# A change to a kernel

A Trainium2 kernel in raw Bass. Each change is traced through the code before it is run; then its result is given, and at the end why.

## The inputs

From the reference program:

~~~python
kernel_name = 'mk_metaformer_d2_conv_nhwc512_r4_d45907'
~~~

The reference program's inputs, by name, type and shape:

~~~text
x: float32 [8, 24, 24, 128]
L0_conv_wq_w: float32 [16, 128]
L0_conv_wq_b: float32 [16]
L0_conv_wk_w: float32 [16, 128]
L0_conv_wk_b: float32 [16]
L0_conv_wv_w: float32 [16, 128]
L0_conv_wv_b: float32 [16]
L0_conv_out_w: float32 [128, 16]
L0_conv_out_b: float32 [128]
L0_conv_w_bias_table: float32 [24, 24]
L0_ffn_router: float32 [128, 8]
L0_ffn_shared_gate: float32 [128, 64]
L0_ffn_shared_up: float32 [128, 64]
L0_ffn_shared_down: float32 [64, 128]
L0_ffn_W_gate: float32 [8, 128, 64]
L0_ffn_W_up: float32 [8, 128, 64]
L0_ffn_W_down: float32 [8, 64, 128]
L1_conv_Wq: float32 [128, 16]
L1_conv_Wk: float32 [128, 16]
L1_conv_Wv: float32 [128, 128]
L1_conv_gamma: float32 [1]
L1_ffn_switch_w: float32 [16, 128]
L1_ffn_switch_b: float32 [16]
L1_ffn_expert_w: float32 [16, 128, 128]
L1_ffn_expert_b: float32 [16, 128]
~~~

## The kernel

This version passes the check below. Parts that the changes do not touch are left out, as marked.

~~~python
from contextlib import ExitStack
import concourse.bass as bass
from concourse import mybir
F32 = mybir.dt.float32
F32R = mybir.dt.float32r
BF16 = mybir.dt.bfloat16
I32 = mybir.dt.int32
ALU = mybir.AluOpType
ACT = mybir.ActivationFunctionType
AX = mybir.AxisListType
B, S, C = 8, 24, 128
SS = S * S
N = B * SS
P = 128
NT = N // P
# ... lines 16 to 19 left out
NB2 = E2 // 2 + 1
E1 = 16
CAP = int(1.2 * N / E1)
SR = P
SLOTS = E1 * 3 * SR
GT = 9
CH = 3 * P
HALF = SS // 2
NB_SS = -(-SS // P)
EPS_C, EPS_T = 1e-6, 1e-5
K_ID, K_TRI, K_ONE, K_DIAG, K_SEL, K_SGN, K_PRI, K_EB = 0, 128, 256, 384, 480, 992, 994, 1026
K_N = K_EB + 16
K_COLS = K_N + NT
class Steps:
    def __init__(self, eng, sem):
        self.eng, self.sem, self.base, self.n = eng, sem, 0, 0
# ... lines 36 to 46 left out
def metaformer_kernel(nc, A, out):
    ctx = ExitStack()
    with ctx:
        def sb(name, shape, dt=F32):
            return ctx.enter_context(nc.sbuf_tensor(name, shape, dt))
        early, early_sems = ExitStack(), []
        def sem(name):
            early_sems.append(early.enter_context(nc.semaphore(name)))
            return early_sems[-1]
        def sems(name, n=2):
            return [sem(f"{name}{j}") for j in range(n)]
        def late_sem(name):
            return ctx.enter_context(nc.semaphore(name))
        def late_sems(name, n=2):
            return [late_sem(f"{name}{j}") for j in range(n)]
        R = sb("R", [P, NT, C])
        konst = sb("konst", [P, K_COLS])
        ident = konst[:, K_ID:K_ID + P]
        xn = [sb(f"xn{p}", [P, GT, C]) for p in range(2)]
        NG = NT // GT
        st_all = sb("st", [P, NG, GT, 6])
        sm_all = sb("sm", [P, NG, 6, GT])
        rstd_all = sb("rstd", [P, NG, GT])
        st, sm, rstd = ([a[:, g] for g in range(NG)] for a in (st_all, sm_all, rstd_all))
        xTf = [sb(f"xTf{p}", [P, CH]) for p in range(2)]
        wide0 = sb("wide0", [P, 2 * NB_SS * NB_SS * P])
        wide1 = sb("wide1", [P, N], F32R)
        wide2 = sb("wide2", [P, N], F32R)
        neg_half = sb("neg_half", [P, 13])
        psum = [ctx.enter_context(nc.psum_tensor(f"ps{j}", [P, 1024], F32)) for j in range(4)]
        bank = [psum[j // 2][:, (j % 2) * 512:(j % 2) * 512 + 512] for j in range(8)]
        slots = nc.dram_tensor("slots", [2 * SLOTS + N, C], F32, kind="Internal").ap()
# ... lines 79 to 83 left out
        def norm_moments(d, ins, n, p, rows, eps, var_ok, mean=0.5):
            moments(d, ins, st[p][:rows, 0:n, :], sm[p], n, rows, eps, var_ok, mean)
# ... lines 86 to 101 left out
        def norm_rstd(n, p, rows, rstd_ok):
            nc.gpsimd.tensor_tensor(rstd[p][:rows, :n], sm[p][:rows, 5, :n], neg_half[:rows, :n],
                                    ALU.pow).then_inc(rstd_ok, 1)
        def norm_apply(src, n, p, rows, xn_ok):
            for t in range(n):
                ins = nc.vector.tensor_scalar(xn[p][:rows, t, :], src[:, t, :], sm[p][:rows, 4, t:t + 1],
                                              rstd[p][:rows, t:t + 1], ALU.subtract, ALU.mult)
            ins.then_inc(xn_ok, 1)
# ... lines 110 to 116 left out
        gu_w = [sb(f"gu_w{h}", [C, wcol + 2 * C], F32R) for h in range(2)]
        wd = sb("wd", [P, NB2, C])
# ... lines 119 to 125 left out
        W_QK, W_V = wcol, wcol + C
# ... lines 127 to 130 left out
        def lsb(name, shape, dt=F32):
            return local.enter_context(nc.sbuf_tensor(name, shape, dt))
# ... lines 133 to 135 left out
        xall = stage1.enter_context(nc.sbuf_tensor("xall", [G96, B * T96, C], F32))
        NB1 = B * T96
        st1 = stage1.enter_context(nc.sbuf_tensor("st1", [G96, NB1, 6], F32))
# ... lines 139 to 154 left out
        with nc.Block() as block:
            @block.sync
            def _(sp):
                for b in range(B):
                    sp.dma_start(xall[:, T96 * b:T96 * (b + 1), :],
                                 A["x"][b].rearrange("(t r) w c -> (r w) t c", r=4)).then_inc(xa_in[b], 16)
                    if b == 0:
                        sp.dma_start(ident, A["konst"][:, K_ID:K_ID + P]).then_inc(ldi, 16)
                        sp.dma_start(wkvq[:], A["wkvq"]).then_inc(ldw, 16)
                    if b == 2:
                        sp.dma_start(bkvq[:], A["bkvq"].to_broadcast([G96, T96 * 3 * HID])).then_inc(ldb, 16)
                for k in range(4):
                    sp.dma_start(tabT[k * S:(k + 1) * S, :], A["tabT"]).then_inc(ldt, 16)
                sp.dma_start(konst[:, K_ID + P:], A["konst"][:, K_ID + P:]).then_inc(ldk, 16)
                sp.wait_ge(wo0, 1)
                sp.dma_start(wo[0:HID, :], A["woT"]).then_inc(ldo, 16)
                sp.dma_start(wo[32:33, :], A["ob"].rearrange("(o c) -> o c", o=1)).then_inc(ldo, 16)
                sp.dma_start(R[:], A["x"].rearrange("b h w c -> (b h w) c").rearrange(
                    "(t p) c -> p t c", p=P)).then_inc(ldr, 16)
                sp.dma_start(wstage[:], A["wstage"]).then_inc(lds, 16)
            @block.gpsimd
            def _(pool):
# ... lines 177 to 197 left out
            def _(dve):
                d = Steps(dve, dve1)
                def variances(i):
                    for b in (2 * i, 2 * i + 1):
                        dve.wait_ge(xa_in[b], 16)
                        for t in range(T96 * b, T96 * (b + 1)):
                            ins = nc.vector.bn_stats(st1[:, t, :], xall[:, t, :])
# ... lines 205 to 217 left out
                def scale(b):
# ... lines 219 to 239 left out
            def _(pe):
# ... lines 241 to 272 left out
            def _(act):
                def copy1(b):
                    act.wait_ge(xaT_ps, b + 1)
                    if b >= 2:
                        act.wait_ge(kvq_ps, b - 1)
                    nc.scalar.activation(xaT[b % 2].rearrange("c (h n) -> c h n", h=2),
                                         psum[b % 2][:].rearrange("c (h n) -> c h n", h=2)[:, :, :HALF],
                                         ACT.Copy).then_inc(xaT_ok, 1)
                copy1(0)
                act.wait_ge(wc_ps, 1)
                nc.scalar.activation(wc[:], bank[7][:, :3 * HID], ACT.Copy).then_inc(wc_ok, 1)
                for b in range(1, B):
                    copy1(b)
# ... lines 286 to 308 left out
        with nc.Block() as block:
            @block.vector
            def _(dve):
                d = Steps(dve, dve2)
                f = Steps(dve, dve3)
                def stats3(n):
                    dve.wait_ge(tok_ok, n + 1)
                    for t in range(3 * n, 3 * n + 3):
                        ins = nc.vector.bn_stats(st[t // GT][:, t % GT, :], R[:, t, :])
# ... lines 318 to 358 left out
            def _(act):
# ... lines 360 to 379 left out
                for g in range(2):
                    act.wait_ge(nm3, g + 1)
                    for t in range(GT):
                        ins = nc.scalar.activation(xn[g][:, t, :], R[:, GT * g + t, :], ACT.Identity,
# ... lines 384 to 387 left out
            def _(pool):
                nc.gpsimd.memset(ytok[:, :2 * SS], 1.0).then_inc(ones2, 1)
                for g in range(NG):
                    pool.wait_ge(var3, g + 1)
                    norm_rstd(GT, g, P, rs3)
                    if g < 2:
                        pool.wait_ge(rs3, g + 1)
                        nc.gpsimd.tensor_tensor(nmr3[g][:], sm[g][:, 4, :], rstd[g][:], ALU.mult).then_inc(nm3, 1)
            @block.sync
            def _(sp):
# ... lines 398 to 416 left out
            def _(pe):
# ... lines 418 to 441 left out
        BEFORE = 2
        var5, rs5, xn5, dve5, k0 = (late_sem(n) for n in "var5 rs5 xn5 dve5 k0".split())
        V = [sb(f"V{p}", [P, NB_SS, C + 1]) for p in range(2)]
        Q = [sb(f"Q{p}", [97, NB_SS * P], F32R) for p in range(3)]
        K = [sb(f"K{p}", [97, NB_SS * P], F32R) for p in range(3)]
        carry = sb("carry", [P, 2, E1])
        lg2 = sb("lg2", [P, NT, E2])
        mx = [sb(f"mx{p}", [P, NB_SS - 1 + P]) for p in range(2)]
# ... lines 450 to 463 stand in the diff
        TH = NT // 2
        EARLY = TH // TB
# ... lines 466 to 472 stand in the diff
        def wide(c):
            return c[:].unsqueeze(2).to_broadcast([P, TH, E2])
        def first_max(d, v, oh, tmp, m):
            pri = konst[:, K_PRI:K_PRI + E2].unsqueeze(1).to_broadcast([P, TH, E2])
# ... lines 477 to 506 left out
        cB = [pt_tiles[0][:, 0:E2 // 2, 0:CH], pt_tiles[1][:, 0:E2 // 2, P:P + CH]]
# ... lines 508 to 513 left out
        with nc.Block() as block:
            @block.gpsimd
            def _(pool):
                nc.gpsimd.memset(wd[H2:P, NB2 - 1, :], 0.0).then_inc(wz3, 1)
            @block.vector
            def _(dve):
                def apply(g):
                    dve.wait_ge(rs3, g + 1)
                    dve.wait_ge(tr3, 3 * (g - 1))
                    for t in range(GT):
                        ins = nc.vector.tensor_scalar(xn[g % 2][:, t, :], R[:, GT * g + t, :], sm[g][:, 4, t:t + 1],
# ... lines 525 to 554 left out
            def _(act):
                for i in range(TRIPS3):
                    for u in range(6):
                        q, n = u % 2, 3 * i + u // 2
                        act.wait_ge(tr3, 6 * i + u + 1)
                        if n:
                            act.wait_ge(lm3[q], n)
                        nc.scalar.activation(xTf[q][:], bank[CB[u]][:, :CH], ACT.Copy)
                        nc.scalar.activation(xTH[:, slice(CH * (6 * i + u), CH * (6 * i + u + 1))], bank[CB[u]][:, :CH],
                                             ACT.Copy).then_inc(xt3, 1)
                act.wait_ge(sl3, 1)
                nc.scalar.activation(ex8[0], d8[0], ACT.Exp).then_inc(ex3, 1)
            @block.tensor
            def _(pe):
# ... lines 569 to 590 left out
        with nc.Block() as block:
            @block.vector
            def _(dve):
                d = Steps(dve, dve3b)
                d.n = TOP2_STEPS
                choose(d, 1)
                weigh(d, 1)
            @block.sync
            def _(sp):
                for j, (first, end) in enumerate(((0, EARLY), (EARLY, NT // TB))):
                    at = slice(first * TB * P, end * TB * P)
                    sp.wait_ge(cH3, end)
                    sp.dma_start(combine_w[:, at], cT[:, at]).then_inc(cs[j], 16)
                    if j == 0:
                        sp.wait_ge(cs[0], 16)
                        spread(sp, 0)
            @block.scalar
            def _(act):
                def high_weights(first, end):
                    for b in range(first, end):
                        act.wait_ge(cps3, b + 1)
                        nc.scalar.activation(cT[:, b * TB * P:(b + 1) * TB * P], bank[b % 8][:E2, :],
                                             ACT.Copy).then_inc(cH3, 1)
# ... lines 614 to 620 stand in the diff
                for b in range(NT // TB):
                    if b == EARLY:
                        pe.wait_ge(spl3, 2)
                    if b >= 8:
                        pe.wait_ge(cH3, b - 7)
                    for t in range(TB):
# ... lines 627 to 639 stand in the diff
        LAG = 3
        def shared(u):
            return u % NB2 == NB2 - 1
        def pair(u):
            return (NB2 - 1) * (u // NB2) + u % NB2
        def pair_unit(v):
# ... lines 646 to 654 stand in the diff
                firsts += [(Q[q][:, SS:], 0.0) for q in range(3)]
                firsts += [(V[p][64:P, NB_SS - 1, :C], 0.0) for p in range(2)]
                firsts += [(V[p][:, :, C:C + 1], 1.0) for p in range(2)] + [(carry[:], 0.0)]
                firsts += [(mx[p][:], 0.0) for p in range(2)] + [(nomax[:], 0.0)]
                firsts += [(pt_tiles[p][64:P, NB_SS - 1, :], 0.0) for p in range(2)]
                firsts += [(pt_tiles[0][:, :, SS:], 0.0), (pt_tiles[1][:, :, :P - SS % P], 0.0)]
                for u in range(UNITS):
                    if shared(u):
                        continue
                    v, c = pair(u), u // NB2
                    pool.wait_ge(cin[c % 2], 32 * (c // 2 + 1))
# ... lines 666 to 686 stand in the diff
                    sp.wait_ge(t_ok, (NB2 - 1) * (c - 1))
                    spread(sp, c)
                sp.wait_ge(z4, 1)
                for c in range(4, CHUNKS):
                    sp.wait_ge(t_ok, (NB2 - 1) * (c - 1))
                    spread(sp, c)
                    for k in range(4 * (c - 4), min(4 * (c - 3), SLOTS // (SR * 12))):
                        sp.dma_start(slots[k * SR * 12:(k + 1) * SR * 12, :].rearrange("(p t) c -> p t c", t=12),
                                     zrow[:SR]).then_inc(zf4, 16)
# ... lines 696 to 705 stand in the diff
                    return nc.tensor.matmul(o, gu_w[1][:, w], xTH[:, at], start=False, stop=True)
                def feed(u):
                    c, k = divmod(u, NB2)
                    tokens = slice(CH * c, CH * (c + 1))
                    if u >= 2:
                        pe.wait_ge(s_ok, u - 1)
                        if shared(u - 2):
                            pe.wait_ge(h_ok, u - 1)
# ... lines 714 to 729 stand in the diff
                        pe.wait_ge(R_ok, c)
                    for t in range(3):
                        last = nc.tensor.transpose(bank[7][:, t * P:(t + 1) * P], y4[c % 2][:, t * P:(t + 1) * P], ident)
                    last.then_inc(zt, 1)
                pe.wait_ge(wz3, 1)
                for u in range(UNITS + LAG):
                    if u < UNITS:
                        feed(u)
                    if u >= LAG:
                        down(u - LAG)
# ... lines 740 to 748 stand in the diff
                        if shared(u - 2):
                            act.wait_ge(h_ok, u - 1)
                        else:
                            act.wait_ge(t_ok, pair(u - 2) + 1)
                    r = rows(u)
                    nc.scalar.activation(s4[u % 2][:r], bank[u % 2][:r, :CH], ACT.Silu).then_inc(s_ok, 1)
                def channels(c):
                    act.wait_ge(dn, NB2 * (c + 1))
                    if c >= 2:
                        act.wait_ge(zt, c - 1)
                    nc.scalar.activation(y4[c % 2], bank[5 + c % 2][:, :CH], ACT.Copy).then_inc(yS, 1)
                silu(0)
# ... lines 761 to 771 stand in the diff
                    if shared(u):
                        dve.wait_ge(s_ok, u + 1)
                        nc.vector.tensor_tensor(h4[u % 3][:H2], bank[u % 2][H2:P, :CH], s4[u % 2][:H2], ALU.mult).then_inc(h_ok, 1)
# ... lines 775 to 827 stand in the diff
        ones = lsb("ones", [P, P], BF16)
        oh = [lsb(f"oh{p}", [P, GT, E1], BF16) for p in range(2)]
        lg = [lsb(f"lg{p}", [P, GT, E1]) for p in range(2)]
        lx = [lsb(f"lx{p}", [P, GT, E1]) for p in range(2)]
# ... lines 832 to 843 stand in the diff
        early.close()
        NBANK = 4
# ... lines 846 to 861 left out
        def adds_by(j):
            k, q = STEPS[j]
# ... lines 864 to 871 stand in the diff
        ye = [spare[:, e * CH:(e + 1) * CH].rearrange("p (t c) -> p t c", c=C) for e in range(NYE)]
        dense_w = lsb("dense_w", [P, GT, E1])
        drop_w = lsb("drop_w", [P, GT])
        wT = lsb("wT", [E1, GT * P])
# ... lines 876 to 888 left out
        rows_in = slots[0:SLOTS, :].rearrange("(e p t) c -> e p t c", e=E1, t=3)
# ... lines 890 to 899 left out
        def tiles(g):
            return slice(GT * g, GT * (g + 1))
        def ahead(n):
            g, chunks = ((n + 3) // 2, (0, 1)) if n % 2 else ((n + 2) // 2, (2,))
            return (g, chunks) if 0 <= g < NG else (None, ())
# ... lines 905 to 925 left out
        def per_expert(c, n=GT):
            return c.unsqueeze(2).to_broadcast([P, n, E1])
# ... lines 928 to 933 stand in the diff
                    pool.wait_ge(xn5, g - 1)
                    norm_rstd(GT, p, P, rs5)
                    pool.wait_ge(rs5, g + 1)
                    pool.wait_ge(t_ps, 3 * (g - 1))
                    for t in range(GT):
                        ins = nc.gpsimd.tensor_scalar(xn[p][:, t, :], R[:, GT * g + t, :], sm[p][:, 4, t:t + 1],
# ... lines 940 to 948 left out
                def rstd6(g):
# ... lines 950 to 952 left out
                    pool.wait_ge(rs6, 2 * g + 1)
                    nc.gpsimd.tensor_tensor(nmr[p][:], sm[p][:, 4, :], rstd[p][:], ALU.mult).then_inc(rs6, 1)
                def rstd_tail(g):
                    n, at = group_size(g), slice(GROUP[g][0] - FIRST2, GROUP[g][1] - FIRST2)
                    pool.wait_ge(var6, g + 1)
# ... lines 958 to 963 stand in the diff
                rstd_tail(2)
                scatter(1, range(0, SPLIT))
# ... lines 966 to 974 left out
                        bass.IndirectOffsetOnAxis(gidx[:, t:t + 1], 0)).then_inc(ga8[t // 3], 16)
            @block.sync
# ... lines 977 to 990 stand in the diff
                sp.wait_ge(sc6[1], 16 * GT)
# ... lines 992 to 998 stand in the diff
                def put_part(part):
                    at = slice(3 * part, 3 * part + 3)
                    sp.wait_ge(r8, part + 1)
                    sp.dma_start(out_t[:, at, :], R[:, at, :]).then_inc(o8, 16)
# ... lines 1003 to 1007 left out
                for part in range(5, ROUTED * 3):
                    put_part(part)
                sp.wait_ge(o8, 16 * (ROUTED * 3 + 2))
            @block.vector
            def _(dve):
# ... lines 1013 to 1022 stand in the diff
                    if k == 0 and n >= 2:
                        dve.wait_ge(mT, n - 1)
# ... lines 1025 to 1033 stand in the diff
                        ALU.mult, ALU.subtract).then_inc(st_ok, 1)
                def low_row(n):
                    dve.wait_ge(mH, n + 1)
                    nc.vector.tensor_tensor(K[n % 3][96:97, :SS], psum[1][0:1, :SS], K[n % 3][64:65, :SS].bitcast(F32),
                                            ALU.subtract).then_inc(mL, 1)
                def attended(n, ks):
                    blocks = i_blocks(n)
                    dve.wait_ge(pv, NB_SS * n + ks[-1] + 1)
                    for k in ks:
                        _, m, _, lo = blocks[k]
# ... lines 1044 to 1047 left out
                    for k in ks:
                        _, m, tile, lo = blocks[k]
# ... lines 1050 to 1053 left out
                def low_halves(n):
                    g, chunks = ahead(n)
                    for c in chunks:
                        dve.wait_ge(t_hi, 3 * g + c + 1)
                        at = slice(g * GN + c * CH, g * GN + (c + 1) * CH)
                        nc.vector.tensor_tensor(lT[:, at], bank[4 + c % 2][:, :CH], hT[:, at].bitcast(F32),
                                                ALU.subtract).then_inc(t_lo, 1)
# ... lines 1061 to 1139 left out
                def weigh_dense(g):
# ... lines 1141 to 1148 left out
                    r.did(nc.vector.tensor_tensor(c[:, 7, k:], c[:, 5, k:], prob[:, first:GROUP[g][1]], ALU.mult))
                    r.wait()
                    nc.vector.tensor_tensor(dense_w[:, at, :], route("oh", g)[:, k:, :], per_expert(c[:, 7, k:], n - k),
                                            ALU.mult).then_inc(dw9, 1)
# ... lines 1153 to 1167 stand in the diff
                                dve.wait_ge(o_ok, NB_SS * 2 * (stats + 1))
                            if k == 0 and n in (0, 1):
                                dve.wait_ge(xn5, stats - 1)
                            elif k == 0 and stats < 2:
                                dve.wait_ge(xn5, stats + 3)
                            for t in range(3 * k, 3 * k + 3):
                                to = st[stats % 2][:, t, :] if stats < 2 or n < 2 else stT[:, t, :]
                                ins = nc.vector.bn_stats(to, R[:, GT * stats + t, :])
# ... lines 1176 to 1191 left out
                            place_index(0)
                        if n == B - 1 and k == 4:
                            add_bias(1, 2)
# ... lines 1195 to 1209 stand in the diff
                    for t in range(first, end):
                        ins = nc.vector.bn_stats(stT[:, t - FIRST2, :], R[:, t, :])
                    return ins
                def moments_tail(g, ins):
# ... lines 1214 to 1235 left out
                def combine(part):
                    dve.wait_ge(ga8[part], 16 * 3)
                    for t in range(3 * part, 3 * part + 3):
                        ins = nc.vector.scalar_tensor_tensor(R[:, t, :], fetched[t // GT][:, t % GT, :], prob[:, t:t + 1],
# ... lines 1240 to 1268 left out
                def add_expert_bias(first, end, b, done, last=True):
                    dve.wait_ge(b9, done)
                    dve.wait_ge(s9, count)
                    ins = nc.vector.tensor_tensor(R[:, first:end, :], R[:, first:end, :],
# ... lines 1273 to 1311 left out
            def _(act):
# ... lines 1313 to 1318 left out
                def router_copy(g, c):
                    act.wait_ge(l_tr, 3 * g + c + 1)
                    if 3 * g + c >= 2:
                        act.wait_ge(l_ps, 3 * g + c - 1)
                    nc.scalar.activation(router_in(g, c)[:], l_bank(g, c)[:, :CH], ACT.Copy).then_inc(l_xt, 1)
# ... lines 1324 to 1330 stand in the diff
                            m = JB[k][1]
                            act.wait_ge(et_ps, NB_SS * n + k + 1)
                            if k == 0 and n >= 2:
                                act.wait_ge(pv, NB_SS * (n - 1))
# ... lines 1335 to 1344 stand in the diff
                            router_copy(behind(n, 5), 0)
                            router_copy(behind(n, 5), 1)
                        if k == 1 and n == B - 2:
# ... lines 1348 to 1350 left out
                        if g is not None and k < 3:
# ... lines 1352 to 1354 left out
                            for t in range(3 * k, 3 * k + 3):
                                ins = nc.scalar.activation(xn_buffer(g)[:, t, :], R[:, GT * g + t, :], ACT.Identity,
                                                           bias=nmr[g % 2][:, t:t + 1], scale=rstd[g % 2][:, t:t + 1])
                            ins.then_inc(xn6, 1)
                        if k == 3 and 0 <= n < B:
# ... lines 1360 to 1362 left out
                            for kk, (_, m) in enumerate(JB):
                                at = kk // 4 * 512 + kk % 4 * C
                                ins = nc.scalar.activation(V[n % 2][:m, kk, :C], psum[2][:m, at:at + C], ACT.Copy,
                                                           scale=gam[:m])
# ... lines 1367 to 1376 left out
                def normalise_tail(c):
                    first, end = TAIL[c]
                    for t in range(first, end):
                        i = t - FIRST2
                        ins = nc.scalar.activation(tail_xn(t), R[:, t, :], ACT.Identity, bias=nmrT[:, i:i + 1],
                                                   scale=rstdT[:, i:i + 1])
# ... lines 1383 to 1421 left out
                nc.scalar.activation(wT[:, :4 * P], bank[4][:E1, :], ACT.Copy).then_inc(wc9, 1)
                act.wait_ge(wt9, 2)
                nc.scalar.activation(wT[:, 4 * P:8 * P], bank[4][:E1, :], ACT.Copy)
# ... lines 1425 to 1431 stand in the diff
                            pe.wait_ge(read, issued[kind])
                def transposes(n):
                    g, chunks = ahead(n)
                    if chunks:
                        pe.wait_ge(xn5, g + 1)
                        banks_empty()
                    for c in chunks:
                        for t in range(3):
                            last = nc.tensor.transpose(bank[4 + c % 2][:, t * P:(t + 1) * P], xn[g % 2][:, 3 * c + t, :],
                                                       ident)
                        last.then_inc(t_ps, 1)
                        issued["T"] += 1
# ... lines 1444 to 1554 left out
                def logits_tail(c):
                    pe.wait_ge(cpT, c + 1)
                    first, end = TAIL[c]
                    base = GROUP[2 if c < 4 else 3][0]
                    for t in range(first, end):
                        last = nc.tensor.matmul(bank[4][:, (t - base) * E1:(t - base + 1) * E1],
# ... lines 1561 to 1568 stand in the diff
                            attend(n - 1, k)
                        if 0 <= n + 1 < B:
# ... lines 1571 to 1578 stand in the diff
                        if k == 2 and g is not None:
                            logits(g, 0)
                            logits(g, 1)
# ... lines 1582 to 1593 left out
                        if 0 <= n - 1 < B and k == NB_SS - 1:
                            attend(n - 1, k)
                    if 0 <= n + 1 < B:
# ... lines 1597 to 1602 stand in the diff
                counts(1, bank[5])
                for k in range(3, NB_SS):
                    attend(B - 1, k)
# ... lines 1606 to 1737 left out
~~~

## The check

Each version is built for the chip and then run in the instruction-level simulator with its race detector on. The run must end, and the outputs must be finite and agree with the reference within bounds. A version can fail by a data race, a semaphore race, a deadlock, NaN or inf, wrong values, a read of memory that it has not written, or a refusal by the build. The simulator fills memory that was never written with NaN and refuses most reads of bytes that still belong to an earlier tile.

## Change 1, to the kernel above

~~~diff
--- before.py
+++ after.py
@@ -450,14 +450,20 @@
         pt_tiles = [wide0[:, p * NB_SS * NB_SS * P:(p + 1) * NB_SS * NB_SS * P].rearrange("j (k i) -> j k i", k=NB_SS)
                     for p in range(2)]
         nomax = sb("nomax", [33, SS])
+        sH = [sb(f"sH{p}", [P, SS], F32R) for p in range(2)]
+        sQK = [sb(f"sQK{p}", [P, SS], F32R) for p in range(2)]
+        NXE = 9
+        xe_all = sb("xe_all", [P, NXE * CH])
+        once = sb("once", [P, 2])
         local = ExitStack()
         ctx.callback(local.close)
         xTH, xTL = wide1, wide2
         lm3, lg3 = sems("lm3"), sems("lg3")
         tr3, xt3, xl3 = (sem(n) for n in "tr3 xt3 xl3".split())
-        dve3b, ex3, spl3, cps3, cH3, sl3, wz3 = (
-            sem(n) for n in "dve3b ex3 spl3 cps3 cH3 sl3 wz3".split())
-        cs, cin = sems("cs"), sems("cin")
+        dve3b, ex3, spl3, cps3, cH3, sl3 = (
+            sem(n) for n in "dve3b ex3 spl3 cps3 cH3 sl3".split())
+        wz3 = late_sem("wz3")
+        cs, cin = late_sems("cs"), late_sems("cin")
         cT = lsb("cT", [E2, N])
         CB = [0, 1, 4, 5, 6, 7]
         TB = 4
@@ -466,7 +472,6 @@
         d8, ex8 = ([a[:, h * TH:(h + 1) * TH] for h in range(2)] for a in (
             lsb("d8", [P, NT, E2]), lsb("ex8", [P, NT, E2])))
         weights = lsb("weights", [P, NT, E2])
-        once = lsb("once", [P, 1])
         w8 = [lsb(f"w8_{k}", [P, TH, E2]) for k in range(3)]
         col = [lsb(f"col{k}", [P, TH]) for k in range(2)]
         TOP2_STEPS = 15
@@ -614,7 +619,7 @@
                 high_weights(0, EARLY)
                 act.wait_ge(sl3, 2)
                 nc.scalar.activation(ex8[1], d8[1], ACT.Exp).then_inc(ex3, 1)
-                nc.scalar.activation(once[0:1, :], konst[0:1, K_ID:K_ID + 1], ACT.Silu)
+                nc.scalar.activation(once[0:1, 0:1], konst[0:1, K_ID:K_ID + 1], ACT.Silu)
                 high_weights(EARLY, NT // TB)
             @block.tensor
             def _(pe):
@@ -627,13 +632,17 @@
                         last = nc.tensor.transpose(bank[b % 8][:E2, t * P:(t + 1) * P], weights[:, b * TB + t, :], ident)
                     last.then_inc(cps3, 1)
         s4 = [wstage[:, q * CH:(q + 1) * CH] for q in range(2)]
-        t4 = [lsb(f"t4_{q}", [P, CH]) for q in range(2)]
-        h4 = [lsb(f"h4_{q}", [P, CH]) for q in range(3)]
+        t4 = [xe_all[:, q * CH:(q + 1) * CH] for q in range(2)]
+        h4 = [xe_all[:, (2 + q) * CH:(3 + q) * CH] for q in range(3)]
         y4 = [xTf[p][:] for p in range(2)]
         g_ps, u_ps, s_ok, t_ok, h_ok, dn, yS, zt, R_ok = (
-            sem(n) for n in "g_ps u_ps s_ok t_ok h_ok dn yS zt R_ok".split())
-        zrow = lsb("zrow", [P, 12, C])
-        z4, zf4 = sem("z4"), sem("zf4")
+            late_sem(n) for n in "g_ps u_ps s_ok t_ok h_ok dn yS zt R_ok".split())
+        zrow = xe_all[:, 5 * CH:9 * CH].rearrange("p (t c) -> p t c", c=C)
+        z4, zf4 = late_sem("z4"), late_sem("zf4")
+        t_ps, t_hi, t_lo, qkh, shh, sth, k6 = (late_sem(n) for n in "t_ps t_hi t_lo qkh shh sth k6".split())
+        qk_in = late_sems("qk_in")
+        hT, lT = wide1, wide2
+        GN = GT * P
         ZFILLS = SLOTS // (SR * 12) + NT // 12
         CHUNKS = N // CH
         UNITS = CHUNKS * NB2
@@ -646,9 +655,14 @@
             return v // (NB2 - 1) * NB2 + v % (NB2 - 1)
         def rows(u):
             return H2 if shared(u) else P
-        with nc.Block() as block:
-            @block.gpsimd
-            def _(pool):
+        STATS_AT, RSTD_AT, NORM_AT = (22, 37), (26, 42), (30, 48)
+        FIRST_T, FIRST_QK = (34, 36, 38), (40, 42, 44, 46)
+        FILLS, QK_FILLS = 27, 15
+        def rows_to(sp, n):
+            q = n % 3
+            sp.dma_start(Q[q][0:64, :SS].bitcast(F32), sQK[n % 2][0:64, :].bitcast(F32)).then_inc(qk_in[n % 2], 16)
+            sp.dma_start(K[q][0:64, :SS].bitcast(F32), sQK[n % 2][64:128, :].bitcast(F32)).then_inc(qk_in[n % 2], 16)
+        def moe_gpsimd(pool):
                 z = Steps(pool, k0)
                 firsts = [(K[q][:], 0.0) for q in range(3)] + [(Q[q][64:97, :], 0.0) for q in range(3)]
                 firsts += [(Q[q][r:r + 1, :], -1.0) for q in range(3) for r in (64, 96)]
@@ -666,21 +680,21 @@
                     pool.wait_ge(s_ok, u + 1)
                     if v >= 2:
                         pool.wait_ge(h_ok, pair_unit(v - 2) + 1)
-                    nc.gpsimd.tensor_tensor(t4[v % 2][:], cB[c % 2][:, u % NB2, :], s4[u % 2], ALU.mult).then_inc(t_ok, 1)
+                    nc.gpsimd.tensor_tensor(t4[v % 2], cB[c % 2][:, u % NB2, :], s4[u % 2], ALU.mult).then_inc(t_ok, 1)
                     if v == 8:
-                        nc.gpsimd.memset(zrow[:], 0.0).then_inc(z4, 1)
-                    elif v > 8 and v - 9 < len(firsts):
-                        ap, value = firsts[v - 9]
+                        nc.gpsimd.memset(zrow, 0.0).then_inc(z4, 1)
+                    elif u in RSTD_AT:
+                        g = RSTD_AT.index(u)
+                        pool.wait_ge(var5, g + 1)
+                        norm_rstd(GT, g, P, rs5)
+                    elif v > 8 and z.n < len(firsts) and u - 1 not in RSTD_AT:
+                        ap, value = firsts[z.n]
                         pool.wait_ge(t_ok, v + 1)
                         z.did(nc.gpsimd.memset(ap.bitcast(F32), value))
                         z.wait()
-                assert len(firsts) <= 39
+                assert z.n == len(firsts) == FILLS
                 z.wait()
-                for g in range(BEFORE):
-                    pool.wait_ge(var5, g + 1)
-                    norm_rstd(GT, g, P, rs5)
-            @block.sync
-            def _(sp):
+        def moe_sync(sp):
                 spread(sp, 1)
                 sp.wait_ge(cs[1], 16)
                 for c in range(2, 4):
@@ -696,10 +710,14 @@
                     if c - 8 in range(NT // 12):
                         first = SLOTS + (c - 8) * P * 12
                         sp.dma_start(slots[first:first + P * 12, :].rearrange("(p t) c -> p t c", t=12),
-                                     zrow[:]).then_inc(zf4, 16)
+                                     zrow).then_inc(zf4, 16)
+                    if c >= CHUNKS - 2:
+                        n = c - CHUNKS + 2
+                        sp.wait_ge(k0, QK_FILLS)
+                        sp.wait_ge(sth, 2 * (n + 1))
+                        rows_to(sp, n)
                 sp.wait_ge(zf4, 16 * ZFILLS)
-            @block.tensor
-            def _(pe):
+        def moe_tensor(pe):
                 def product3(o, w, at):
                     nc.tensor.matmul(o, gu_w[0][:, w], xTH[:, at], start=True, stop=False)
                     nc.tensor.matmul(o, gu_w[0][:, w], xTL[:, at], start=False, stop=False)
@@ -714,16 +732,33 @@
                     product3(bank[u % 2][:, :CH], slice(2 * k * P, (2 * k + 1) * P), tokens).then_inc(g_ps, 1)
                     if not shared(u):
                         v = pair(u)
-                        if v >= 3:
-                            pe.wait_ge(h_ok, pair_unit(v - 3) + 1)
-                        product3(bank[2 + v % 3][:, :CH], slice((2 * k + 1) * P, (2 * k + 2) * P), tokens).then_inc(u_ps, 1)
+                        if v >= 2:
+                            pe.wait_ge(h_ok, pair_unit(v - 2) + 1)
+                        product3(bank[2 + v % 2][:, :CH], slice((2 * k + 1) * P, (2 * k + 2) * P), tokens).then_inc(u_ps, 1)
                 def down(u):
                     c, k = divmod(u, NB2)
                     o, q = bank[5 + c % 2][:, :CH], u % 3
                     if k == 0 and c >= 2:
                         pe.wait_ge(yS, c - 1)
                     pe.wait_ge(h_ok, u + 1)
-                    nc.tensor.matmul(o, wd[:, k, :], h4[q][:], start=k == 0, stop=k == NB2 - 1).then_inc(dn, 1)
+                    nc.tensor.matmul(o, wd[:, k, :], h4[q], start=k == 0, stop=k == NB2 - 1).then_inc(dn, 1)
+                def first_transposes(c):
+                    pe.wait_ge(xn5, 1)
+                    if c:
+                        pe.wait_ge(t_lo, c)
+                    for t in range(3):
+                        last = nc.tensor.transpose(bank[4][:, t * P:(t + 1) * P], xn[0][:, 3 * c + t, :], ident)
+                    last.then_inc(t_ps, 1)
+                def first_qk(n, h):
+                    pe.wait_ge(t_lo, 3)
+                    if n or h:
+                        pe.wait_ge(sth, 2 * n + h)
+                    w = slice(W_QK, W_QK + C)
+                    o = bank[4][:, :HALF]
+                    at = slice(n * SS + h * HALF, n * SS + (h + 1) * HALF)
+                    nc.tensor.matmul(o, gu_w[0][:, w], hT[:, at], start=True, stop=False)
+                    nc.tensor.matmul(o, gu_w[0][:, w], lT[:, at], start=False, stop=False)
+                    nc.tensor.matmul(o, gu_w[1][:, w], hT[:, at], start=False, stop=True).then_inc(qkh, 1)
                 def back(c):
                     pe.wait_ge(yS, c + 1)
                     if c:
@@ -740,9 +775,12 @@
                     c, k = divmod(u - LAG - 1, NB2)
                     if k == 0 and c >= 1:
                         back(c - 1)
-                back(CHUNKS - 1)
-            @block.scalar
-            def _(act):
+                    if u in FIRST_T:
+                        first_transposes(FIRST_T.index(u))
+                    if u in FIRST_QK:
+                        first_qk(*divmod(FIRST_QK.index(u), 2))
+                return back
+        def moe_scalar(act):
                 def silu(u):
                     act.wait_ge(g_ps, u + 1)
                     if u >= 2:
@@ -761,11 +799,22 @@
                 for u in range(UNITS + LAG + 1):
                     if u + 1 < UNITS:
                         silu(u + 1)
+                    if u + 1 == UNITS:
+                        nc.scalar.activation(once[0:1, 1:2], konst[0:1, K_ID:K_ID + 1], ACT.Exp)
+                    if u in FIRST_T:
+                        c = FIRST_T.index(u)
+                        act.wait_ge(t_ps, c + 1)
+                        act.wait_ge(g_ps, 3 * NB2)
+                        nc.scalar.activation(hT[:, c * CH:(c + 1) * CH], bank[4][:, :CH], ACT.Copy).then_inc(t_hi, 1)
+                    if u in FIRST_QK:
+                        j = FIRST_QK.index(u)
+                        act.wait_ge(qkh, j + 1)
+                        nc.scalar.activation(sH[j // 2][:, j % 2 * HALF:(j % 2 + 1) * HALF], bank[4][:, :HALF], ACT.Copy,
+                                             scale=konst[:, K_SGN:K_SGN + 1]).then_inc(shh, 1)
                     c, k = divmod(u - LAG + 1, NB2)
                     if k == 0 and c >= 1:
                         channels(c - 1)
-            @block.vector
-            def _(dve):
+        def moe_vector(dve):
                 def hidden(u):
                     if u >= 3:
                         dve.wait_ge(dn, u - 2)
@@ -775,53 +824,66 @@
                     else:
                         dve.wait_ge(u_ps, pair(u) + 1)
                         dve.wait_ge(t_ok, pair(u) + 1)
-                        nc.vector.tensor_tensor(h4[u % 3][:], bank[2 + pair(u) % 3][:, :CH], t4[pair(u) % 2][:],
+                        nc.vector.tensor_tensor(h4[u % 3], bank[2 + pair(u) % 2][:, :CH], t4[pair(u) % 2],
                                                 ALU.mult).then_inc(h_ok, 1)
                 def residual(c):
                     dve.wait_ge(zt, c + 1)
                     at = slice(3 * c, 3 * c + 3)
                     nc.vector.tensor_tensor(R[:, at, :], R[:, at, :], bank[7][:, :CH].rearrange("p (t c) -> p t c", c=C),
                                             ALU.add).then_inc(R_ok, 1)
-                def ahead(u):
-                    if u < 6:
-                        g = u // 3
-                        for t in range(3 * (u % 3), 3 * (u % 3) + 3):
-                            ins = nc.vector.bn_stats(st[g][:, t, :], R[:, GT * g + t, :])
-                        if u % 3 == 2:
-                            norm_moments(f, ins, GT, g, P, EPS_C, var5)
-                    elif u < 9:
-                        if u == 6:
-                            dve.wait_ge(rs5, 1)
-                        for t in range(3 * (u - 6), 3 * (u - 6) + 3):
-                            ins = nc.vector.tensor_scalar(xn[0][:, t, :], R[:, t, :], sm[0][:, 4, t:t + 1],
-                                                          rstd[0][:, t:t + 1], ALU.subtract, ALU.mult)
-                        if u == 8:
-                            ins.then_inc(xn5, 1)
+                def stats(g, part):
+                    if part == 0:
+                        dve.wait_ge(R_ok, 3 * (g + 1))
+                    for t in range(3 * part, 3 * part + 3):
+                        ins = nc.vector.bn_stats(st[g][:, t, :], R[:, GT * g + t, :])
+                    if part == 2:
+                        norm_moments(f, ins, GT, g, P, EPS_C, var5)
+                def normalised(g, part):
+                    if part == 0:
+                        dve.wait_ge(rs5, g + 1)
+                    for t in range(3 * part, 3 * part + 3):
+                        ins = nc.vector.tensor_scalar(xn[g][:, t, :], R[:, GT * g + t, :], sm[g][:, 4, t:t + 1],
+                                                      rstd[g][:, t:t + 1], ALU.subtract, ALU.mult)
+                    if part == 2:
+                        ins.then_inc(xn5, 1)
+                def first_low(c):
+                    dve.wait_ge(t_hi, c + 1)
+                    at = slice(c * CH, (c + 1) * CH)
+                    nc.vector.tensor_tensor(lT[:, at], bank[4][:, :CH], hT[:, at].bitcast(F32), ALU.subtract).then_inc(t_lo, 1)
+                def first_stack(n, h):
+                    dve.wait_ge(shh, 2 * n + h + 1)
+                    at = slice(h * HALF, (h + 1) * HALF)
+                    nc.vector.scalar_tensor_tensor(sQK[n][:, at], bank[4][:, :HALF], konst[:, K_SGN + 1:K_SGN + 2],
+                                                   sH[n][:, at].bitcast(F32), ALU.mult, ALU.subtract).then_inc(sth, 1)
                 f = Steps(dve, dve5)
-                for u in range(UNITS + LAG + 2):
+                for u in range(UNITS + 1):
                     if u < UNITS:
                         hidden(u)
                     c, k = divmod(u - LAG - 2, NB2)
                     if k == 0 and c >= 1:
                         residual(c - 1)
-                    if UNITS - 2 * NB2 <= u < UNITS:
-                        if u == UNITS - 2 * NB2:
-                            dve.wait_ge(R_ok, CHUNKS // 2)
-                        ahead(u - UNITS + 2 * NB2)
-                residual(CHUNKS - 1)
+                    for g in range(BEFORE):
+                        if u - STATS_AT[g] in range(3):
+                            stats(g, u - STATS_AT[g])
+                        if u - NORM_AT[g] in range(3):
+                            normalised(g, u - NORM_AT[g])
+                    if u in FIRST_T:
+                        first_low(FIRST_T.index(u))
+                    if u in FIRST_QK:
+                        first_stack(*divmod(FIRST_QK.index(u), 2))
+                    if u == UNITS - 7:
+                        nc.vector.tensor_copy(tri[:], konst[:, K_TRI:K_TRI + P]).then_inc(k6, 1)
+                        nc.vector.tensor_copy(ones[:], konst[:, K_ONE:K_ONE + P]).then_inc(k6, 1)
+                return residual
         local.close()
-        GN = GT * P
         JB = [(k * P, min(P, SS - k * P)) for k in range(NB_SS)]
         PT = pt_tiles
         PT_AT = [0, P - SS % P]
-        hT, lT = wide1, wide2
         SPLIT = 5
         gidx = sb("gidx", [P, NT], I32)
         prob = sb("prob", [P, NT])
         local = ExitStack()
         ctx.callback(local.close)
-        sH = [lsb(f"sH{p}", [P, SS], F32R) for p in range(2)]
-        sQK = [lsb(f"sQK{p}", [P, SS], F32R) for p in range(2)]
         rs = [lsb(f"rs{p}", [P, NB_SS]) for p in range(2)]
         nmr = [lsb(f"nmr{p}", [P, GT]) for p in range(2)]
         tri = lsb("tri", [P, P], BF16)
@@ -832,12 +894,11 @@
         w1 = [lsb(f"w1_{p}", [P, GT, E1]) for p in range(2)]
         cm = [lsb(f"cm{p}", [P, 8, GT]) for p in range(2)]
         sidx = [lsb(f"sidx{p}", [P, GT], I32) for p in range(2)]
-        var6, rs6, xn6, t_ps, t_hi, t_lo, qk_ps, sh_ok, st_ok, qk_in = (
-            late_sem(n) for n in "var6 rs6 xn6 t_ps t_hi t_lo qk_ps sh_ok st_ok qk_in".split())
-        qk_in = [qk_in, late_sem("qk_in1")]
+        var6, rs6, xn6, qk_ps, sh_ok, st_ok = (
+            late_sem(n) for n in "var6 rs6 xn6 qk_ps sh_ok st_ok".split())
         no_max = late_sem("no_max")
-        v_ps, v_ok, e_ps, mx_ok, mT, mH, mL, et_ps, pt_ok, pv, o_ok, k6 = (
-            late_sem(n) for n in "v_ps v_ok e_ps mx_ok mT mH mL et_ps pt_ok pv o_ok k6".split())
+        v_ps, v_ok, e_ps, mx_ok, mT, mH, mL, et_ps, pt_ok, pv, o_ok = (
+            late_sem(n) for n in "v_ps v_ok e_ps mx_ok mT mH mL et_ps pt_ok pv o_ok".split())
         l_tr, l_xt, l_ps, lg_ok, d6, ex6, oh6, cnt6, cr6, sx6, rr5, r6 = (
             late_sem(n) for n in "l_tr l_xt l_ps lg_ok d6 ex6 oh6 cnt6 cr6 sx6 rr5 r6".split())
         sc6 = late_sems("sc6")
@@ -864,8 +925,8 @@
             return adds_before(k) + len(SETS[k]) * (1 + 4 * (q + 1))
         def adds_for_banks(j):
             return max((adds_by(i) for i in range(j) if set(step_banks(i)) & set(step_banks(j))), default=0)
-        NXE, NYE = 9, 6
-        xe = [lsb(f"xe{e}", [SR, 3, C]) for e in range(NXE)]
+        NYE = 6
+        xe = [xe_all[:SR, e * CH:(e + 1) * CH].rearrange("p (t c) -> p t c", c=C) for e in range(NXE)]
         fetched = [xn[0][:], xn[1][:], wide0[:, GT * C:2 * GT * C].rearrange("p (t c) -> p t c", c=C)]
         xeT = [wide0[:, 2 * GT * C + q * CH:2 * GT * C + (q + 1) * CH] for q in range(NBANK)]
         spare = wide0[:SR, 2 * GT * C + NBANK * CH:]
@@ -928,6 +989,7 @@
         with nc.Block() as block:
             @block.gpsimd
             def _(pool):
+                moe_gpsimd(pool)
                 for g in range(BEFORE, NG):
                     p = g % 2
                     pool.wait_ge(var5, g + 1)
@@ -958,6 +1020,7 @@
                     nc.gpsimd.tensor_tensor(rstdT[:, at], smT[g - 2][:, 5, :], neg_half[:, :n], ALU.pow).then_inc(rs6, 1)
                     pool.wait_ge(rs6, 2 * g + 1)
                     nc.gpsimd.tensor_tensor(nmrT[:, at], smT[g - 2][:, 4, :], rstdT[:, at], ALU.mult).then_inc(rs6, 1)
+                pool.wait_ge(zf4, 16 * ZFILLS)
                 rstd6(0)
                 rstd6(1)
                 scatter(0, range(GT))
@@ -977,14 +1040,14 @@
             def _(sp):
                 for done in early_sems:
                     sp.sem_clear(done)
-                for n in range(B):
+                moe_sync(sp)
+                sp.wait_ge(k0, FILLS)
+                for n in range(2, B):
                     q = n % 3
-                    sp.wait_ge(st_ok, n + 1)
+                    sp.wait_ge(st_ok, n - 1)
                     if n >= 3:
                         sp.wait_ge(et_ps, NB_SS * (n - 2))
-                    sp.dma_start(Q[q][0:64, :SS].bitcast(F32), sQK[n % 2][0:64, :].bitcast(F32)).then_inc(qk_in[n % 2], 16)
-                    sp.dma_start(K[q][0:64, :SS].bitcast(F32), sQK[n % 2][64:128, :].bitcast(F32)).then_inc(
-                        qk_in[n % 2], 16)
+                    rows_to(sp, n)
                     if n >= 3:
                         sp.dma_start(K[q][64:97, :SS].bitcast(F32), nomax[:]).then_inc(no_max, 16)
                 sp.wait_ge(sc6[0], 16 * GT * 2)
@@ -992,7 +1055,7 @@
                 for e in range(E1):
                     if e >= NXE:
                         sp.wait_ge(tr7, e - NXE + 1)
-                    sp.dma_start(xe[e % NXE][:], rows_in[e]).then_inc(in7[e], 16)
+                    sp.dma_start(xe[e % NXE], rows_in[e]).then_inc(in7[e], 16)
                 def put_dense(first, end, done):
                     sp.wait_ge(d8o, done)
                     sp.dma_start(out_t[:, first:end, :], R[:, first:end, :]).then_inc(o8, 16)
@@ -1013,10 +1076,6 @@
                 d = Steps(dve, dve5)
                 o_step = Steps(dve, rr5)
                 r = Steps(dve, r6)
-                def apply5(g):
-                    p = g % 2
-                    dve.wait_ge(rs5, g + 1)
-                    norm_apply(R[:, tiles(g), :], GT, p, P, xn5)
                 def maximum(n, k):
                     m = JB[k][1]
                     dve.wait_ge(e_ps, NB_SS * n + k + 1)
@@ -1025,9 +1084,8 @@
                     nc.vector.tensor_reduce(mx[n % 2][:m, k:k + 1], halves(psum[e_pair(n, k)], m), AX.XY,
                                             ALU.max).then_inc(mx_ok, 1)
                 def stack(n):
-                    dve.wait_ge(sh_ok, n + 1)
-                    if n >= 2:
-                        dve.wait_ge(qk_in[n % 2], 32 * (n // 2))
+                    dve.wait_ge(sh_ok, n - 1)
+                    dve.wait_ge(qk_in[n % 2], 32 * (n // 2))
                     nc.vector.scalar_tensor_tensor(
                         sQK[n % 2][:].rearrange("r (h n) -> r h n", h=2), halves(psum[2]), konst[:, K_SGN + 1:K_SGN + 2],
                         sH[n % 2][:].bitcast(F32).rearrange("r (h n) -> r h n", h=2),
@@ -1153,15 +1211,16 @@
                     nc.vector.tensor_tensor(drop_w[:, at], prob[:, first:GROUP[g][1]], c[:, 7, k:],
                                             ALU.subtract).then_inc(dw9, 1)
                 d.base = BEFORE * NORM_STEPS
-                nc.vector.tensor_copy(tri[:], konst[:, K_TRI:K_TRI + P]).then_inc(k6, 1)
-                nc.vector.tensor_copy(ones[:], konst[:, K_ONE:K_ONE + P]).then_inc(k6, 1)
-                low_halves(-3)
-                for n in range(-2, B):
+                residual = moe_vector(dve)
+                dve.wait_ge(k0, FILLS)
+                for n in range(-1, B):
                     stats = n + 2 if n in (0, 1) else behind(n, 3)
                     for k in range(NB_SS):
                         if 0 <= n + 1 < B:
                             maximum(n + 1, k)
-                        if k == 0 and n + 2 < B:
+                        if n == -1 and k == 1:
+                            residual(CHUNKS - 1)
+                        if k == 0 and 0 <= n < B - 2:
                             stack(n + 2)
                         if stats is not None and k < 3:
                             if k == 0 and n not in (0, 1):
@@ -1195,15 +1254,11 @@
                     if stats is not None and n < B - 1:
                         norm_moments(d, ins, GT, stats % 2, P, EPS_C if n in (0, 1) else EPS_T,
                                      var5 if n in (0, 1) else var6, mean=0.5 if n in (0, 1) else -0.5)
-                    if n == -2:
-                        low_halves(n)
-                        apply5(1)
                     if 0 <= n + 1 < B:
                         low_row(n + 1)
                     if behind(n, 5) == 0:
                         add_bias(0, 2)
-                    if n > -2:
-                        low_halves(n)
+                    low_halves(n)
                     if 0 <= n - 1 < B:
                         attended(n - 1, (3, 4))
                 def stats_tail(first, end):
@@ -1324,7 +1379,8 @@
                 def route_exp(g):
                     act.wait_ge(d6, g + 1)
                     nc.scalar.activation(route("lx", g), route("lx", g), ACT.Exp).then_inc(ex6, 1)
-                for n in range(-3, B):
+                moe_scalar(act)
+                for n in range(-1, B):
                     g = behind(n, 4)
                     for k in range(NB_SS):
                         if 0 <= n < B:
@@ -1335,10 +1391,12 @@
                             at = slice(PT_AT[n % 2], PT_AT[n % 2] + SS)
                             nc.scalar.activation(PT[n % 2][:m, k, at].rearrange("j (h n) -> j h n", h=2),
                                                  halves(psum[0], m), ACT.Exp).then_inc(pt_ok, 1)
-                        if k == 0 and 0 <= n + 2 < B:
-                            act.wait_ge(qk_ps, n + 3)
-                            if n >= 0:
-                                act.wait_ge(st_ok, n + 1)
+                        if k == 0 and 0 <= n < B - 2:
+                            act.wait_ge(qk_ps, n + 1)
+                            if n < 2:
+                                act.wait_ge(sth, 2 * (n + 1))
+                            else:
+                                act.wait_ge(st_ok, n - 1)
                             nc.scalar.activation(sH[n % 2][:].rearrange("r (h n) -> r h n", h=2), halves(psum[2]),
                                                  ACT.Copy, scale=konst[:, K_SGN:K_SGN + 1]).then_inc(sh_ok, 1)
                         if k == 1 and behind(n, 5) is not None:
@@ -1425,7 +1483,7 @@
                 nc.scalar.activation(wT[:, 8 * P:], bank[5][:E1, :P], ACT.Copy).then_inc(wc9, 1)
             @block.tensor
             def _(pe):
-                issued = dict(T=0, QK=0, V=0, L=0, C=0)
+                issued = dict(T=3, QK=0, V=0, L=0, C=0)
                 def banks_empty():
                     for kind, read in (("T", t_lo), ("QK", st_ok), ("V", v_ok), ("L", lg_ok), ("C", cr6)):
                         if issued[kind]:
@@ -1561,8 +1619,8 @@
                                                 tail_xT(c)[:, (t - first) * P:(t - first + 1) * P], rt1[:],
                                                 start=True, stop=True)
                     last.then_inc(lcT, 1)
-                transposes(-3)
-                for n in range(-2, B):
+                back = moe_tensor(pe)
+                for n in range(-1, B):
                     g = behind(n, 5)
                     for k in range(NB_SS):
                         if 0 <= n - 1 < B and k < NB_SS - 1:
@@ -1571,8 +1629,10 @@
                             energies(n + 1, k)
                         if 0 <= n < B:
                             energies_T(n, k)
-                        if k == 0 and n + 2 < B:
+                        if k == 0 and 0 <= n < B - 2:
                             project_qk(n + 2)
+                        if k == 1 and n == -1:
+                            back(CHUNKS - 1)
                         if k == 1 and g is not None:
                             router_transposes(g, 0)
                             router_transposes(g, 1)
@@ -1597,6 +1657,9 @@
                         maxima_row(n + 1)
                     if g == 0:
                         logits(0, 2)
+                    if n == -1:
+                        pe.wait_ge(sth, 4)
+                        pe.wait_ge(R_ok, CHUNKS)
                     transposes(n)
                 for k in range(3):
                     attend(B - 1, k)
~~~

### Trace

1. Hunks in order.
   - `sH`, `sQK`, `xe_all`, `once` become persistent; `wz3`, `cs`, `cin` become late semaphores.
   - `once` grows to two columns.
   - `t4`, `h4`, `zrow` become views of `xe_all`; MoE semaphores become late; `qkh shh sth` are new.
   - The MoE block becomes `moe_*` functions called inside the last block.
   - Pool: fills by `z.n`, with `norm_rstd` at u=26 and 42. Sync: `rows_to` at c=10, 11.
   - PE: the up product ring shrinks to banks 2, 3; bank 4 takes `first_transposes` and `first_qk`.
   - ACT: Exp preload, `hT` and `sH` copies. DVE: `stats`, `normalised`, `first_low`, `first_stack`, `tri`/`ones`.
   - The last block starts at n=-1 with counts shifted; `back(11)` and `residual(11)` move to n=-1, k=1.

2. Constants. `assert len(firsts) <= 39` equals non-shared units minus 9, so NB2=5, pairs=48, UNITS=60, CHUNKS=12. `firsts` holds 3+3+6+3+2+2+1+2+1+2+2 = 27 entries; the first 15 are the K and Q ones. Both constants match.

3. Does Pool place all 27 fills? v=9 is u=11. Fills land at 11-13, 15-18, 20-23, 25, 28, 30-33, 35-38, 40, 41, 45-48, with 26, 27, 42, 43 skipped. That is 3+4+4+1+1+4+4+2+4 = 27, the last at u=48. The build assertion holds provided `did` counts `n` (its class body is left out).

4. Statistics timing. DVE issues `residual(c)` at u=5c+10, so `residual(2)` is at 20 and `residual(5)` at 35. `stats(0)` at 22 waits `R_ok` 3 and `stats(1)` at 37 waits 6; both come from earlier DVE iterations. `var5` 1 comes at u=24, before Pool's wait at 26; `var5` 2 comes at 39, before 42. `normalised` waits `rs5` 1 at u=30 and 2 at 48. No cycle: DVE at 24 needs Pool only through unit 23.

5. The two-bank up ring. `pe.wait_ge(h_ok, pair_unit(v - 2) + 1)` frees bank `2 + v % 2`. For u=35, v=28: `pair_unit(26)`=32, so `h_ok` 33 is needed. DVE `hidden(32)` needs `dn` 30, that is `down(29)` at PE u=32, already past. For u=42, v=34: `h_ok` 41 from `hidden(40)`, needing `down(37)` at PE u=40. The ring is sound.

6. Can bank 4 deadlock? At u=34 PE transposes after `feed(34)`, waiting only for `xn5` 1 (DVE u=32). ACT at u=34 first runs `silu(35)`, needing `g_ps` 36 from `feed(35)`, which PE reaches without ACT's copy. ACT then raises `t_hi` 1 and DVE u=34 raises `t_lo` 1. `first_transposes(1)` at u=36 waits for that. `feed(36)` needs `h_ok` 35, and `hidden(34)` precedes `first_low(0)` in the loop. At u=40 `first_qk(0,0)` needs `t_lo` 3 (DVE u=38, after `silu(39)`, whose `feed(39)` follows the transpose at 38). At u=42 `sth` 1 needs ACT's u=40 copy after `silu(41)`, whose `feed(41)` lies before. At u=46 the same offsets give `sth` 3 from DVE u=44. No cycle.

7. Bank 4 overlap. The Trainium skill's PSUM page says two engines in one bank and quadrant at once collide, even two readers. ACT reads, then `t_hi` or `shh`, then DVE reads, then `t_lo` or `sth`, then PE writes. Every pair is ordered. `down` uses banks 5, 6 and `back` bank 7.

8. Does `hT`, which is `xTH`, get overwritten while still read? Columns 0..1151 belong to chunks 0..2, units 0..14. ACT's `act.wait_ge(g_ps, 3 * NB2)` is 15. Unit 14 is shared and has only the first product; MATMULs complete in program order per the Trainium skill's TensorE page, so earlier products are done. `lT` follows through `t_hi`. Images 0 and 1 need exactly 1152 columns.

9. `rows_to`. At c=10 SP waits `k0` 15 and `sth` 2 (DVE u=42); at c=11 `sth` 4 (u=46). `spread(11)` is issued before the second wait, and Pool needs it only at u=55. `stack(2)` waits `qk_in[0]` 32, the full count of two DMAs, before rewriting `sQK[0]`. SP then waits `st_ok` n-1, which is 1 for n=2. `sH[0]` is rewritten after `sth` 2, `sH[1]` after `sth` 4, and image 4 after `st_ok` 1. Counts agree.

10. Fills formerly closed by a block end. DVE waits `k0` 27 before `maximum(0, 0)` writes `mx`. PE gets the Q and K fills through SP's `k0` wait and `qk_in`, if `energies` waits for it (its body is left out). The V and `pt_tiles` fills reach PE through DVE's `mx_ok`, raised after `k0` 27.

11. Semaphore clears. SP runs `sem_clear` over `early_sems` while other engines already run the MoE. Those printed functions use `g_ps`, `cin`, `cs`, `wz3`, `z4`, `zf4`, `k0`, `t_ps` and the like, all `late_sem` now. All are allocated before `early.close()`, so none shares a cleared number. DMAs that may still be in flight raise `cs` and `cin`, which are no longer cleared.

12. Reuse of old local bytes. `tri` and `ones` may lie over `cT`, whose second DMA might be unfinished at the block end. SP waits `cs[1]` before `spread(2)`; Pool waits that `cin`; DVE at u=53 has waited `t_ok` from later chunks. Ordered.

13. `xe_all` is 9·1536 = 13824 B, equal to `t4`+`h4`+`zrow` and to the old `xe`. Only the two stacks, 9216 B, are newly live in the middle phase; they were already live late beside `xe`. The full total cannot be formed because allocations are left out. `zrow` is safe because SP waits `zf4`; Pool also waits `zf4` before scattering into `slots`.

14. The seam. PE's loop ends at u=62, so `back(11)` would fall at 64 and is called at n=-1. DVE's range ends at 60 with `residual(10)`. ACT's `channels(11)` falls at u=62, with `dn` 60. PE runs `energies(0, 0)` and `(0, 1)`, then `back(11)`; DVE runs `maximum` for the same two, then `residual(11)` on `zt` 12. The order matches. `transposes(-1)` writes banks 4, 5 after `sth` 4 and `R_ok` 12, which implies `yS` 12, so channel reads of bank 5 are over. `issued` T=3 matches `t_lo` 3.

15. Which banks does `energies(0, k)` write? `e_pair` is left out. Banks 0-3 would be free, because `down(59)` waited `h_ok` 60, after `s_ok` 60 and every up product. Banks 6 or 7 would need `yS` or `R_ok`; this cannot be settled from the printed lines.

16. Same-engine reads of R. The Trainium skill says VectorE's drain does not make a read after a write safe. Main `bn_stats` at n=0, 1 read tiles 18..35. `back(11)` waits `R_ok` 11 and DVE waits `zt` 12. PE waits `R_ok` 12 before `transposes(-1)`, and DVE then waits `t_hi` in `low_halves(-1)`. Both orders reach DVE.

17. Forecast: no failing line appears. The riskiest new access is the early write of `hT` over `xTH`, closed by `act.wait_ge(g_ps, 3 * NB2)`; the remaining doubt is the left-out `e_pair`. A pass is expected.

Verdict before the run: it passes the check (chance of passing: 79 in 100).

### Result

The version passed the check.

## Why change 1 passed

A near version failed with a data race:

~~~text
RaceCondition: Single-core race (core 0)
READ(R) without proper synchronization with prior op WRITE(R) which is DVE instruction #365, but this READ is only synchronized with DVE instructions through #364.
Prior Instruction I-2127 : DVE TensorTensor wait:S[zt]>=11 out=[dt.float32@R_set+3840:[[4608, 128], [1, 384]]] in=[dt.float32@R_set+3840:[[4608, 128], [1, 384]], dt.float32@ps3_set+512:[[1024, 128], [1, 384]]] op=AluOpType.add  update:S[R_ok]++1
Current Instruction I-2132 : DVE TensorTensor wait:S[zt]>=11 out=[dt.float32@R_set+3840:[[4608, 128], [1, 384]]] in=[dt.float32@R_set+3840:[[4608, 128], [1, 384]], dt.float32@ps3_set+512:[[1024, 128], [1, 384]]] op=AluOpType.add  update:S[R_ok]++1
~~~

From that version to this one:

~~~diff
--- before.py
+++ after.py
@@ -1219,6 +1219,6 @@
                         if 0 <= n + 1 < B:
                             maximum(n + 1, k)
-                        if n == -1 and k in (0, 2):
-                            residual(CHUNKS - 2 + k // 2)
+                        if n == -1 and k == 1:
+                            residual(CHUNKS - 1)
                         if k == 0 and 0 <= n < B - 2:
                             stack(n + 2)
~~~

The fragile place is the seam where the MoE's vector work ends and the attention loop begins. `for u in range(UNITS + 1):` reaches u=60, where `divmod(u - LAG - 2, NB2)` gives (11, 0), so `residual(10)` is issued there. Only `residual(11)` remains, and `if n == -1 and k == 1:` with `residual(CHUNKS - 1)` issues it once; its wait on `zt` 12 is met by `back(CHUNKS - 1)`, which the tensor queue runs at the same n and k.

The near version ran `residual(CHUNKS - 2 + k // 2)` at k=0 and 2, so the update of chunk 10 was issued a second time. Its message names that pair: I-2127 and I-2132 both wait `zt` 11 and both update `R_set+3840`, which is tile 30, or 3·10. I-2127 has already waited for that count, so the wait of I-2132 adds nothing and nothing orders I-2132's read after I-2127's write. The message requires such an order, and the Trainium skill's VectorE page agrees that the drain does not make a same-engine read after a write safe.

In this version chunk 11 covers tiles 33 to 35, disjoint from chunk 10's 30 to 32, and waits `zt` 12. The duplicate would also have added to tiles 30 to 32 twice and brought `R_ok` to 12 before chunk 11 was written (not run).

On a chip. No chip run of this version is shown, and a pass in the simulator leaves that open.

The trace in hindsight. The forecast was right. Step 14 decided it: the vector range "ends at 60 with `residual(10)`", leaving exactly one residual for n=-1. Step 16 then closed the later `bn_stats` reads through `zt` 12 and `t_hi`. The recount gives 27 fills, `h_ok` 33 and 41, `sth` 1 to 4, and 13824 B for `xe_all`.

Step 15 rested on the left-out `e_pair`, step 10 partly on the left-out body of `energies`, and step 12 guessed where `tri` and `ones` lie. Step 13 formed no space total. The pass settles these for the build and the simulator only.

To carry over. When the tail of a loop of read-modify-write updates moves elsewhere, compute the last index the shortened loop still issues and check that each update is issued exactly once. A repeat whose semaphore count its engine has already waited for gets no order from that wait, even on the same VectorE queue.
